# RWKV phase: layer-norm statistics moved from the vector engine to accumulating scalar-engine passes, with the variance finished on GpSimd

A Trainium2 kernel in raw Bass, reviewed for correctness before it was run.

## The reference

~~~python
import numpy as np
import jax
import jax.numpy as jnp
def _softmax(x, axis=-1):
    return jax.nn.softmax(x, axis=axis)
def _gelu(x):
    return jax.nn.gelu(x, approximate=True)
def _silu(x):
    return jax.nn.silu(x)
def _sigmoid(x):
    return jax.nn.sigmoid(x)
def _layernorm(x, axis=-1, eps=1e-05):
    m = jnp.mean(x, axis=axis, keepdims=True)
    v = jnp.var(x, axis=axis, keepdims=True)
    return (x - m) / jnp.sqrt(v + eps)
def _scatter_add(tgt, idx, src, axis=0):
    return tgt.at[idx].add(src)
def _segment_sum(src, seg, n):
    return jax.ops.segment_sum(src, seg, n)
kernel_name = 'mk_macaron_d2_jaxref_r8_de8af8'
def setup_inputs(seed: int=0):
    np.random.seed(seed)
    _w = jnp.asarray
    def _L0_attn_setup():
        import jax, jax.numpy as jnp
        import numpy as np
        B, TT, C, H, T = (4, 512, 128, 16, 128)
        K = C // H
        HEAD_DIV = 8.0
        EPS = 1e-05
        LAYER_ID, N_LAYER = (12, 24)
        key = jax.random.key(seed)
        ks = jax.random.split(key, 8)
        r01 = LAYER_ID / (N_LAYER - 1)
        r1a0 = 1.0 - LAYER_ID / N_LAYER
        ddd = (jnp.arange(C, dtype=jnp.float32) / C).reshape(1, 1, C)
        h = jnp.arange(H, dtype=jnp.float32)
        scale = 0.02
        return {'xq': jax.random.normal(ks[0], (B, TT, C), jnp.float32), 'time_mix_k': ddd ** r1a0, 'time_mix_v': ddd ** r1a0 + 0.3 * r01, 'time_mix_r': ddd ** (0.5 * r1a0), 'time_mix_g': ddd ** (0.5 * r1a0), 'time_decay': -8.0 + 7.0 * (h / (H - 1)) ** (0.7 + 1.3 * r01), 'time_faaaa': r01 * (1.0 - h / (H - 1)), 'W_r': jax.random.normal(ks[1], (C, C), jnp.float32) * scale, 'W_k': jax.random.normal(ks[2], (C, C), jnp.float32) * scale, 'W_v': jax.random.normal(ks[3], (C, C), jnp.float32) * scale, 'W_g': jax.random.normal(ks[4], (C, C), jnp.float32) * scale, 'W_o': jax.random.normal(ks[5], (C, C), jnp.float32) * scale, 'ln_w': jnp.ones((C,), jnp.float32), 'ln_b': jnp.zeros((C,), jnp.float32)}
    _L0_attn_in = _L0_attn_setup()
    def _L0_ffn_setup():
        import jax, jax.numpy as jnp
        import numpy as np
        B, S, H = (2, 128, 128)
        E, F = (8, 512)
        GATE_TEMP = 0.1
        key = jax.random.key(seed)
        ks = jax.random.split(key, 6)
        s_h = 1.0 / np.sqrt(H)
        s_f = 1.0 / np.sqrt(F)
        return {'hidden_states': jax.random.normal(ks[0], (B, S, H), dtype=jnp.float32), 'w_router': jax.random.normal(ks[1], (H, E), dtype=jnp.float32) * s_h, 'w_gating': jax.random.normal(ks[2], (H, E), dtype=jnp.float32) * s_h, 'w_gate': jax.random.normal(ks[3], (E, H, F), dtype=jnp.float32) * s_h, 'w_up': jax.random.normal(ks[4], (E, H, F), dtype=jnp.float32) * s_h, 'w_down': jax.random.normal(ks[5], (E, F, H), dtype=jnp.float32) * s_f}
    _L0_ffn_in = _L0_ffn_setup()
    def _L1_attn_setup():
        import jax, jax.numpy as jnp
        import numpy as np
        D_MODEL = 128
        NUM_HEADS = 16
        D_K = D_MODEL // NUM_HEADS
        B, S = (4, 256)
        key = jax.random.key(seed)
        k1, k2, k3 = jax.random.split(key, 3)
        x = jax.random.normal(k1, (B, S, D_MODEL), dtype=jnp.float32)
        w_qkv = jax.random.normal(k2, (3, NUM_HEADS, D_K, D_MODEL), dtype=jnp.float32) / np.sqrt(D_MODEL)
        w_o = jax.random.normal(k3, (D_MODEL, D_MODEL), dtype=jnp.float32) / np.sqrt(D_MODEL)
        return {'x': x, 'w_qkv': w_qkv, 'w_o': w_o}
    _L1_attn_in = _L1_attn_setup()
    def _L1_ffn_setup():
        import jax, jax.numpy as jnp
        import numpy as np
        B, S, D, E = (2, 256, 128, 8)
        key = jax.random.key(seed)
        ks = jax.random.split(key, 5)
        x = jax.random.normal(ks[0], (B, S, D), dtype=jnp.float32)
        router_w = jax.random.normal(ks[1], (E, D), dtype=jnp.float32) * 0.02
        router_b = jnp.zeros((E,), dtype=jnp.float32)
        expert_w = jax.random.normal(ks[2], (E, D, D), dtype=jnp.float32) * 0.02
        expert_b = jnp.zeros((E, D), dtype=jnp.float32)
        return {'x': x, 'router_w': router_w, 'router_b': router_b, 'expert_w': expert_w, 'expert_b': expert_b}
    _L1_ffn_in = _L1_ffn_setup()
    _d = {'L0_attn_xq': _L0_attn_in['xq'], 'L0_attn_time_mix_k': _L0_attn_in['time_mix_k'], 'L0_attn_time_mix_v': _L0_attn_in['time_mix_v'], 'L0_attn_time_mix_r': _L0_attn_in['time_mix_r'], 'L0_attn_time_mix_g': _L0_attn_in['time_mix_g'], 'L0_attn_time_decay': _L0_attn_in['time_decay'], 'L0_attn_time_faaaa': _L0_attn_in['time_faaaa'], 'L0_attn_W_r': _L0_attn_in['W_r'], 'L0_attn_W_k': _L0_attn_in['W_k'], 'L0_attn_W_v': _L0_attn_in['W_v'], 'L0_attn_W_g': _L0_attn_in['W_g'], 'L0_attn_W_o': _L0_attn_in['W_o'], 'L0_attn_ln_w': _L0_attn_in['ln_w'], 'L0_attn_ln_b': _L0_attn_in['ln_b'], 'L0_ffn_w_router': _L0_ffn_in['w_router'], 'L0_ffn_w_gating': _L0_ffn_in['w_gating'], 'L0_ffn_w_gate': _L0_ffn_in['w_gate'], 'L0_ffn_w_up': _L0_ffn_in['w_up'], 'L0_ffn_w_down': _L0_ffn_in['w_down'], 'L1_attn_w_qkv': _L1_attn_in['w_qkv'], 'L1_attn_w_o': _L1_attn_in['w_o'], 'L1_ffn_router_w': _L1_ffn_in['router_w'], 'L1_ffn_router_b': _L1_ffn_in['router_b'], 'L1_ffn_expert_w': _L1_ffn_in['expert_w'], 'L1_ffn_expert_b': _L1_ffn_in['expert_b']}
    _x0 = _d['L0_attn_xq']
    _d['L0_attn_xq'] = jax.random.normal(jax.random.fold_in(jax.random.key(seed), 1), (8, 512, 128), dtype=_x0.dtype)
    del _x0
    return _d
def reference(L0_attn_xq, L0_attn_time_mix_k, L0_attn_time_mix_v, L0_attn_time_mix_r, L0_attn_time_mix_g, L0_attn_time_decay, L0_attn_time_faaaa, L0_attn_W_r, L0_attn_W_k, L0_attn_W_v, L0_attn_W_g, L0_attn_W_o, L0_attn_ln_w, L0_attn_ln_b, L0_ffn_w_router, L0_ffn_w_gating, L0_ffn_w_gate, L0_ffn_w_up, L0_ffn_w_down, L1_attn_w_qkv, L1_attn_w_o, L1_ffn_router_w, L1_ffn_router_b, L1_ffn_expert_w, L1_ffn_expert_b):
    def _L0_attn_ref(xq, time_mix_k, time_mix_v, time_mix_r, time_mix_g, time_decay, time_faaaa, W_r, W_k, W_v, W_g, W_o, ln_w, ln_b):
        import jax, jax.numpy as jnp
        import numpy as np
        B, TT, C, H, T = (4, 512, 128, 16, 128)
        K = C // H
        HEAD_DIV = 8.0
        EPS = 1e-05
        LAYER_ID, N_LAYER = (12, 24)
        x = xq
        B_, TT_, C_ = x.shape
        N = TT_ // T
        xx = jnp.pad(x, ((0, 0), (1, 0), (0, 0)))[:, :-1]
        xr = x * time_mix_r + xx * (1 - time_mix_r)
        xk = x * time_mix_k + xx * (1 - time_mix_k)
        xv = x * time_mix_v + xx * (1 - time_mix_v)
        xg = x * time_mix_g + xx * (1 - time_mix_g)
        r = (xr @ W_r.T).reshape(B_, TT_, H, K).transpose(0, 2, 1, 3)
        k = (xk @ W_k.T).reshape(B_, TT_, H, K).transpose(0, 2, 1, 3)
        v = (xv @ W_v.T).reshape(B_, TT_, H, K).transpose(0, 2, 1, 3)
        g = jax.nn.silu(xg @ W_g.T)
        decay = jnp.exp(-jnp.exp(time_decay))
        u = time_faaaa
        ws = decay ** T
        i_idx = jnp.arange(T)
        wb = decay[:, None] ** i_idx
        wk = decay[:, None] ** (T - 1 - i_idx)
        diff = i_idx[:, None] - i_idx[None, :]
        pw = decay[:, None, None] ** jnp.maximum(diff - 1, 0)
        w_mat = jnp.where(diff > 0, pw, 0.0) + jnp.eye(T, dtype=x.dtype) * u[:, None, None]
        rc = r.reshape(B_, H, N, T, K).transpose(2, 0, 1, 3, 4)
        kc = k.reshape(B_, H, N, T, K).transpose(2, 0, 1, 3, 4)
        vc = v.reshape(B_, H, N, T, K).transpose(2, 0, 1, 3, 4)
        s0 = jnp.zeros((B_, H, K, K), x.dtype)
        def step(s, chunk):
            rr, kk, vv = chunk
            att = jnp.einsum('bhik,bhjk->bhij', rr, kk) * w_mat
            out = att @ vv + jnp.einsum('bhik,bhkv->bhiv', rr, s) * wb[None, :, :, None]
            s_new = ws[None, :, None, None] * s + jnp.einsum('bhjk,bhjv->bhkv', kk * wk[None, :, :, None], vv)
            return (s_new, out)
        _, xo = jax.lax.scan(step, s0, (rc, kc, vc))
        xo = xo.transpose(1, 0, 3, 2, 4).reshape(B_, TT_, H, K)
        y = xo / HEAD_DIV
        mu = y.mean(-1, keepdims=True)
        var = y.var(-1, keepdims=True)
        y = (y - mu) / jnp.sqrt(var + EPS)
        y = y * ln_w.reshape(H, K) + ln_b.reshape(H, K)
        y = y.reshape(B_, TT_, C_)
        return y * g @ W_o.T
    def _L0_ffn_ref(hidden_states, w_router, w_gating, w_gate, w_up, w_down):
        import jax, jax.numpy as jnp
        import numpy as np
        B, S, H = (2, 128, 128)
        E, F = (8, 512)
        GATE_TEMP = 0.1
        x = hidden_states
        router_probs = jax.nn.softmax(jnp.einsum('bsh,he->bse', x, w_router), axis=-1)
        gate_weights = jax.nn.softmax(jnp.einsum('bsh,he->bse', x, w_gating) / GATE_TEMP, axis=-1)
        g = jnp.einsum('bsh,ehf->ebsf', x, w_gate)
        u = jnp.einsum('bsh,ehf->ebsf', x, w_up)
        h = jax.nn.silu(g) * u
        expert_out = jnp.einsum('ebsf,efh->ebsh', h, w_down)
        cw = router_probs * gate_weights
        cw = cw / (jnp.sum(cw, axis=-1, keepdims=True) + 1e-09)
        out = jnp.einsum('ebsh,bse->bsh', expert_out, cw)
        return out
    def _L1_attn_ref(x, w_qkv, w_o):
        import jax, jax.numpy as jnp
        import numpy as np
        D_MODEL = 128
        NUM_HEADS = 16
        D_K = D_MODEL // NUM_HEADS
        B, S = (4, 256)
        seq_len = x.shape[-2]
        d_k = w_qkv.shape[-2]
        qkv = jnp.einsum('bsm,qhkm->qbhsk', x, w_qkv)
        Q, K, V = (qkv[0], qkv[1], qkv[2])
        scores = jnp.einsum('bhsk,bhtk->bhst', Q, K) / jnp.sqrt(jnp.asarray(d_k, x.dtype))
        causal = jnp.tril(jnp.ones((seq_len, seq_len), dtype=bool))
        scores = jnp.where(causal, scores, -jnp.inf)
        probs = jax.nn.softmax(scores, axis=-1)
        attn = jnp.einsum('bhst,bhtk->bhsk', probs, V)
        b, h, s, k = attn.shape
        attn_cat = jnp.transpose(attn, (0, 2, 1, 3)).reshape(b, s, h * k)
        return jnp.einsum('bsd,md->bsm', attn_cat, w_o)
    def _L1_ffn_ref(x, router_w, router_b, expert_w, expert_b):
        import jax, jax.numpy as jnp
        import numpy as np
        B, S, D, E = (2, 256, 128, 8)
        logits = jnp.einsum('bsd,ed->bse', x, router_w) + router_b
        probs = jax.nn.softmax(logits, axis=-1)
        weights = jnp.max(probs, axis=-1)
        top1 = jnp.argmax(probs, axis=-1)
        y_all = jnp.einsum('bsd,eod->bseo', x, expert_w) + expert_b
        y = jnp.take_along_axis(y_all, top1[:, :, None, None], axis=2)[:, :, 0, :]
        out = y * weights[:, :, None]
        return out
    x = L0_attn_xq
    x = x + 0.5 * _L0_ffn_ref(_layernorm(x, axis=-1), L0_ffn_w_router, L0_ffn_w_gating, L0_ffn_w_gate, L0_ffn_w_up, L0_ffn_w_down)
    x = x + _L0_attn_ref(_layernorm(x, axis=-1), L0_attn_time_mix_k, L0_attn_time_mix_v, L0_attn_time_mix_r, L0_attn_time_mix_g, L0_attn_time_decay, L0_attn_time_faaaa, L0_attn_W_r, L0_attn_W_k, L0_attn_W_v, L0_attn_W_g, L0_attn_W_o, L0_attn_ln_w, L0_attn_ln_b)
    x = x + 0.5 * _L0_ffn_ref(_layernorm(x, axis=-1), L0_ffn_w_router, L0_ffn_w_gating, L0_ffn_w_gate, L0_ffn_w_up, L0_ffn_w_down)
    x = x + 0.5 * _L1_ffn_ref(_layernorm(x, axis=-1), L1_ffn_router_w, L1_ffn_router_b, L1_ffn_expert_w, L1_ffn_expert_b)
    x = x + _L1_attn_ref(_layernorm(x, axis=-1), L1_attn_w_qkv, L1_attn_w_o)
    x = x + 0.5 * _L1_ffn_ref(_layernorm(x, axis=-1), L1_ffn_router_w, L1_ffn_router_b, L1_ffn_expert_w, L1_ffn_expert_b)
    return x
_drawn_inputs = setup_inputs
def setup_inputs(seed=0):
    import zlib
    import numpy as np
    out = dict(_drawn_inputs(seed))
    spreads = {'L0_attn_ln_w': (1.0, 0.6),
     'L0_attn_ln_b': (0.0, 0.8),
     'L1_ffn_router_b': (0.0, 0.291),
     'L1_ffn_expert_b': (0.0, 0.509)}
    factors = {'L0_attn_time_mix_k': 5.936,
     'L0_attn_time_mix_v': 6.916,
     'L0_attn_time_mix_r': 6.074,
     'L0_attn_time_mix_g': 6.757,
     'L0_attn_time_decay': 3.972,
     'L0_attn_time_faaaa': 8.0}
    for name, (base, spread) in spreads.items():
        noise = np.random.default_rng([zlib.crc32(name.encode()), seed]).standard_normal(out[name].shape)
        drawn = base * np.exp(spread * noise) if base else spread * noise
        out[name] = jnp.asarray(drawn.astype(out[name].dtype))
    for name, factor in factors.items():
        out[name] = (out[name] * factor).astype(out[name].dtype)
    return out
~~~

## The kernel before

This version passed the check below.

Parts that the change does not touch are left out, as marked.

~~~python
from contextlib import ExitStack
import concourse.bass as bass
import numpy as np
from concourse import mybir
F32 = mybir.dt.float32
F16 = mybir.dt.float16
BF16 = mybir.dt.bfloat16
ALU = mybir.AluOpType
ACT = mybir.ActivationFunctionType
AX_X = mybir.AxisListType.X
ds = bass.ds
P = 128
BANK = 512
LN_EPS = 1e-5
GN_EPS = 1e-5
HEAD_DIV = 8.0
GATE_TEMP = 0.1
W_UP = 2.0 ** 6
W_DOWN = 1.0 / W_UP
E_OUT = 2.0 ** 15
M_UP = 2.0 ** 12
M_DOWN = 1.0 / M_UP
NEG_BIG = -1e30
EXP_CAP = 1e30
NB, S, C = 8, 512, 128
SUB = S // P
NS = NB * SUB
E, F = 8, 512
H, K = 16, 8
NG, HG = 4, 4
GC = HG * K
HR = P // HG
PARTS = 4
MAX_ROW = PARTS - 1
FC = F // P
CHUNKS = E * FC
AHEAD = 3
HSLOTS = 4
LEAD = 2 * SUB
XPAD = 16
XW = S + XPAD
R_SCALE = float(1.0 / np.sqrt(np.float32(K)))
PHASES = ("F", "R", "F", "E", "M", "E")
# ... lines 44 to 49 left out
LIN, LIN_N = columns([("mixed", 4 * C), ("wo_r", C), ("experts", E * C), ("router", E), ("q", C), ("k", C), ("v", C), ("wo_m", C)])
COL, COL_N = columns([("mix", 4), ("decay_row", 1), ("ln_w", 1), ("ln_b", 1), ("decay", H), ("bonus", H)])
CON, CON_N = columns([("ident", P), ("logit_scale", LEAD * 2 * E), ("distance", P), ("later", P), ("position", P), ("to_end", 1),
                      ("head_mean", P), ("head_mean16", H), ("same_head", P), ("rev_index", SUB * E), ("row_head", HG), ("max_row", 1),
                      ("v_head", HG * C)])
HALF, HALF_N = columns([("ident", P), ("ones", P), ("k_hi", NG * P), ("k_lo", NG * P),
                        ("q_hi", NG * P), ("q_lo", NG * P), ("pick_expert", E * P)])
HALF_LOADED, EXPERT_ROWS = HALF["k_hi"][0], HALF["pick_expert"][0]
BIG, BIG_N = columns([("ident", P), ("keys_after", P), ("queries_before", P)])
def build(nc, x, ffn_router, ffn_w, lin, col, bias, con, half, big, out):
    with ExitStack() as ctx:
        def sb(name, cols, dt=F32):
            return ctx.enter_context(nc.sbuf_tensor(name, [P, cols], dt))
        def sem(name):
            return ctx.enter_context(nc.semaphore(name))
        psum = ctx.enter_context(nc.psum_tensor("psum", [P, 8 * BANK], F32))
        def bank(i, a=0, b=BANK):
            return psum[:, i * BANK + a:i * BANK + b]
        x_tok = sb("x_tok", NS * C)
        x_hi = sb("x_hi", NB * XW, F16)
        x_lo = sb("x_lo", NB * XW, F16)
        con_sb = sb("con_sb", CON_N)
        half_sb = sb("half_sb", HALF_LOADED, F16)
        big_sb = sb("big_sb", BIG_N, BF16)
        col_sb = sb("col_sb", COL_N)
        neg_half = sb("neg_half", SUB * H)
        gn_eps = sb("gn_eps", 1)
        e_const = sb("e_const", 2 * E)
        raw = sb("raw", LIN_N + E * C + E)
        bias_raw = raw[:, LIN_N:LIN_N + E * C + E]
        ffn_g = [sb(f"ffn_gate_{h}", E * F, F16) for h in ("hi", "lo")]
        ffn_u = [sb(f"ffn_up_{h}", E * F, F16) for h in ("hi", "lo")]
        ffn_d = [sb(f"ffn_down_{h}", E * F, F16) for h in ("hi", "lo")]
        fr_w = [sb(f"fr_{h}", 2 * E, F16) for h in ("hi", "lo")]
        fr_raw = sb("fr_raw", 2 * E)
        ln_stat = sb("ln_stat", SUB * 6)
        ln_mv = sb("ln_mv", SUB * 2)
        ln_var = sb("ln_var", SUB)
        ln_rstd = sb("ln_rstd", SUB)
        ln_neg = sb("ln_neg", SUB)
        minus = sb("minus", P, F16)[:]
        x_norm = sb("x_norm", S)
        SCRATCH = 25928
        scratch = sb("scratch", SCRATCH + S)
        x_halves = scratch[:, SCRATCH:SCRATCH + S].bitcast(F16)
        place, limit = [0], [SCRATCH]
        def carve(cols, dt=F32):
            n = cols if dt == F32 else (cols + 1) // 2
            t = scratch[:, place[0]:place[0] + n]
            place[0] += n
            assert place[0] <= limit[0], (place[0], limit[0])
            return t if dt == F32 else t.bitcast(dt)
        def carve_from(a, b=SCRATCH):
            place[0], limit[0] = a, b
        lg = carve(SUB * 2 * E)
        lg_max = carve(SUB * 2)
        lg_shift = carve(SUB * 2 * E)
        lg_exp = carve(SUB * 2 * E)
        sm_sum = carve(SUB * 2)
        cw_num = carve(SUB * E)
        cw_sum = carve(SUB)
        cw_eps = carve(SUB)
        cw_den = carve(SUB)
        cw_rec = carve(SUB)
        cw_new = carve(SUB * E)
# ... lines 115 to 179 left out
        TILE_W = [S, S - P, S - P]
        probs = [[ffn_g[q][:].bitcast(F32)] + [carve(HG * w) for w in TILE_W[1:]] for q in range(2)]
        v_aug = [w[:].bitcast(F32) for w in ffn_d]
        VAR = 3 * C
# ... lines 184 to 205 left out
        KV, Y, PROJ, ATT = 0, 1, 3, 4
# ... lines 207 to 212 left out
        ident16 = half_("ident")
        def sub(t, s, n=1):
            return t[:, ds(s * P, n * P)]
        def intra(h):
# ... lines 217 to 246 left out
        ROUTE_STEPS = 8
# ... lines 248 to 257 left out
        E_STEPS = 4
# ... lines 259 to 269 left out
        VECTOR_LOWS = 6
        MORE_LOWS = sum(k % 4 != 2 for k in range(VECTOR_LOWS))
# ... lines 272 to 283 left out
        def begin(eng, i):
# ... lines 285 to 291 left out
            if before["kind"] == "R":
                eng.wait_ge(s_rout, NB + 1)
            if before["kind"] == "M":
                eng.wait_ge(s_mout, NB)
# ... lines 296 to 325 left out
        PIECES = [[(0, 0)], [(1, 0)], [(2, 0), (3, 2 * P)]]
        TILES = [(i, r, pieces) for i, pieces in enumerate(PIECES) for r in range(HG)]
        KT = len(TILES)
        UNITS = NB * NG
        QT = 6
        OPENED = 4
# ... lines 332 to 335 left out
        SCORED, USED = KT * NG, 2 * SUB
        @block.sync
        def _(sp):
            def load_x(b):
                sp.dma_start(x_tok[:, b * S:(b + 1) * S], x[:, b * S:(b + 1) * S]).then_inc(s_x[min(b, 2)], 16)
            con_first, half_first = CON["head_mean"][0], HALF["ones"][0]
            load_x(0)
# ... lines 343 to 361 left out
            sp.wait_ge(s_bz, 1)
            sp.dma_start(bias_raw[32:33, :], bias[0:1, :]).then_inc(s_lin, 16)
            sp.dma_start(bias_raw[64:65, :], bias[1:2, :]).then_inc(s_lin, 16)
            sp.wait_ge(s_lin, 48)
            def x_high(n, b):
# ... lines 367 to 440 left out
                        k_load(b + 1, 1)
                        k_load(b + 1, 2)
                        k_load(b + 1, 3)
                    max_rows(u + 2)
                    max_rows(u + 3)
                    if more:
                        max_rows(u + 4)
                    turn_x(4 + (b + 2) // NB, (b + 2) % NB)
            attention()
            turn_x(5, 2)
            for b in range(NB - 1):
                if b + 3 < NB:
                    turn_x(5, b + 3)
                sp.wait_ge(s_eadd, plan[-1]["use"] * NS + SUB * (b + 1) + LEAD)
                sp.dma_start(out[:, b * S:(b + 1) * S], x_tok[:, b * S:(b + 1) * S]).then_inc(s_st, 16)
            for s in range(SUB * (NB - 1), NS):
                sp.wait_ge(s_elast, s - SUB * (NB - 1) + 1)
                sp.dma_start(out[:, s * P:(s + 1) * P], sub(x_tok, s)).then_inc(s_st, 16)
            sp.wait_ge(s_st, 16 * (NB - 1 + SUB))
        @block.gpsimd
        def _(pool):
            def prep_rstd(n):
                pool.wait_ge(s_var, n + SUB)
                pool.tensor_tensor(ln_rstd[:], ln_var[:], neg_half[:, 0:SUB], ALU.pow).then_inc(s_rstd, SUB)
            def x_lower(n):
                pool.wait_ge(s_xhi, n + SUB)
                pool.tensor_tensor(x_halves[:, S:2 * S], x_norm[:], x_halves[:, 0:S], ALU.subtract).then_inc(s_xlo, SUB)
            pool.memset(neg_half[:], -0.5).then_inc(s_pool_const, 1)
            pool.memset(e_const[:], float(np.exp(1.0))).then_inc(s_pool_const, 1)
            pool.memset(by(x_hi[:], NB)[:, :, 0:XPAD], 0.0).then_inc(s_pool_const, 1)
            pool.memset(by(x_lo[:], NB)[:, :, 0:XPAD], 0.0).then_inc(s_pool_const, 1)
            pool.memset(gn_eps[:], GN_EPS).then_inc(s_pool_const, 1)
            pool.wait_ge(s_pool_const, 2)
            def clear_bias():
                pool.wait_ge(s_wlo, 3 * E)
                pool.memset(bias_raw, 0.0).then_inc(s_bz, 1)
            def ffn(ph, start, rest):
                f, n0 = ph["use"], ph["n0"]
                r0, c0, q0 = f * NB, f * NB * CHUNKS, f * NB * E
                def exps(r, q):
                    pool.wait_ge(s_lgs, r + 1)
                    c = slice(q * 2 * E, (q + 1) * 2 * E)
                    pool.tensor_tensor(lg_exp[:, c], e_const[:], lg_shift[:, c], ALU.pow).then_inc(s_exp, 1)
                def h_low(c, k, opening):
                    if low_on_vector(k, opening):
                        return
                    r = k % HSLOTS
                    pool.wait_ge(s_hhi, c + 1)
                    pool.tensor_tensor(h_lo[r], h32[r], h_hi[r], ALU.subtract).then_inc(s_plo, 1)
# ... lines 490 to 526 left out
            def moe(ph):
                n0, use = ph["n0"], ph["use"]
                t0 = use * NS
                def norm(bx):
                    n = n0 + SUB * bx
                    pool.wait_ge(s_rstd, n + SUB)
                    pool.wait_ge(s_xlo, n)
                    for q in range(SUB):
                        ins = pool.tensor_scalar(x_norm[:, q * P:(q + 1) * P], sub(x_tok, SUB * (bx % NB) + q), ln_neg[:, q:q + 1],
                                                 ln_rstd[:, q:q + 1], ALU.add, ALU.mult)
                    ins.then_inc(s_xn, SUB)
                def add(b):
                    pool.wait_ge(s_ez, t0 + SUB * (b + 1) + SUB)
                    pool.tensor_tensor(seq(x_tok, b), seq(x_tok, b), e_z[b % 2], ALU.add).then_inc(s_eadd, SUB)
                if use == 0:
                    begin(pool, ph["i"])
# ... lines 543 to 564 left out
            def rwkv(ph, late=None):
                n0 = ph["n0"]
                def norm(bx):
                    n = n0 + SUB * bx
                    pool.wait_ge(s_rstd, n + SUB)
                    pool.wait_ge(s_xlo, n)
                    for q in range(SUB):
                        ins = pool.tensor_scalar(x_norm[:, q * P:(q + 1) * P], sub(x_tok, SUB * (bx % NB) + q), ln_neg[:, q:q + 1],
                                                 ln_rstd[:, q:q + 1], ALU.add, ALU.mult)
                    ins.then_inc(s_xn, SUB)
                def gn_rstd(b):
                    pool.wait_ge(s_gvar, b + 1)
                    g_var, g_rstd = gn_set(b)[4:6]
                    pool.tensor_tensor(g_rstd, g_var, neg_half[:, 0:SUB * H], ALU.pow).then_inc(s_grstd, 1)
                def gate_low(b):
                    pool.wait_ge(s_yghi, b + 1)
                    pool.tensor_tensor(y_parts[1], gn_set(b)[1], y_parts[0], ALU.subtract).then_inc(s_yglo, 1)
                if late is not None:
                    if late == 8:
                        gate_low(NB - 1)
                    return
                last = NB + 2 if ph["next"] else NB
                begin(pool, ph["i"])
                for b in range(NB):
                    if b + 3 < last:
                        prep_rstd(n0 + SUB * (b + 3))
                        norm(b + 3)
                    if b:
                        gate_low(b - 1)
                    if b + 3 < last:
                        x_lower(n0 + SUB * (b + 3))
                gn_rstd(NB - 1)
            def attention(ph, start, rest):
                n0 = ph["n0"]
                zero = pool.to_reg(0.0)
                def mask(u, g, j):
                    i, at = min(j, 2), 2 * P * (j == SUB - 1)
                    pool.wait_ge(s_mset, 6)
                    pool.wait_ge(s_p2exp, KT * u + HG * (i + 1) + 2)
                    diagonals = by(probs[g % 2][i], HG)[:, :, at:at + P]
                    pool.affine_select(diagonals, diagonals, [[0, HG], [1, P]], ALU.is_ge, zero, base=0, channel_multiplier=-1).then_inc(s_pmask, 1)
                def norm(bx):
                    n = n0 + SUB * bx
                    pool.wait_ge(s_rstd, n + SUB)
                    pool.wait_ge(s_xlo, n)
                    for q in range(SUB):
                        ins = pool.tensor_scalar(x_norm[:, q * P:(q + 1) * P], sub(x_tok, SUB * (bx % NB) + q), ln_neg[:, q:q + 1],
                                                 ln_rstd[:, q:q + 1], ALU.add, ALU.mult)
                    ins.then_inc(s_xn, SUB)
                begin(pool, ph["i"])
                for b in range(NB):
# ... lines 616 to 623 left out
                    prep_rstd(n0 + SUB * b + LEAD)
                    mask(u + 1, 1, 3)
                    norm(b + 2)
                    mask(u + 2, 2, 0)
                    mask(u + 2, 2, 1)
                    mask(u + 2, 2, 2)
                    mask(u + 2, 2, 3)
                    x_lower(n0 + SUB * b + LEAD)
                    mask(u + 3, 3, 0)
                    mask(u + 3, 3, 1)
                    mask(u + 3, 3, 2)
                    mask(u + 3, 3, 3)
            for ph in plan:
                if ph["kind"] == "F":
                    ffn(ph, (1, 2) if ph["i"] == 0 else (), True)
                elif ph["kind"] == "M":
                    attention(ph, 0, True)
                else:
                    dict(E=moe, R=rwkv)[ph["kind"]](ph)
        @block.scalar
        def _(act):
            def prep_xT(n, b, at=6):
                act.wait_ge(s_xT, n + SUB)
                act.activation(xseq(x_hi, b), prep_psum(at), ACT.Copy).then_inc(s_xhi, SUB)
            def x_upper(n):
                act.wait_ge(s_xn, n + SUB)
                if not (isinstance(n, int) and n == LEAD):
                    act.wait_ge(s_xturn, turned(n))
                act.activation(x_halves[:, 0:S], x_norm[:], ACT.Copy).then_inc(s_xhi, SUB)
            def ffn(ph, start, rest):
                f, n0 = ph["use"], ph["n0"]
                r0, c0 = f * NB, f * NB * CHUNKS
                def split_weight(e, t):
                    if t == 0:
                        act.wait_ge(s_wraw[e % 2], 16 * (e // 2 + 1))
                    a = 3 * F * (e % 2) + t * F
                    act.activation((ffn_g, ffn_u, ffn_d)[t][0][:, e * F:(e + 1) * F], raw[:, a:a + F], ACT.Copy, scale=W_UP).then_inc(s_whi, 1)
                def silu(c, k):
                    act.wait_ge(s_g, c + 1)
                    if k >= 2 or f:
                        act.wait_ge(s_h, c - 1)
                    act.activation(gate_act[k % 2], bank(k % 2), ACT.Silu, scale=W_DOWN).then_inc(s_s, 1)
                def h_high(c, k):
                    act.wait_ge(s_h, c + 1)
                    act.wait_ge(s_hfree, c + 1)
                    act.activation(h_hi[k % HSLOTS], h32[k % HSLOTS], ACT.Copy).then_inc(s_hhi, 1)
                def rwkv_rates():
                    act.wait_ge(s_con1, 48)
                    act.activation(w_key, col_("decay"), ACT.Exp).then_inc(s_rexp, 1)
# ... lines 673 to 677 left out
                def rwkv_positions():
                    act.activation(w_key, decay_neg, ACT.Exp, scale=con_("to_end"))
                    act.activation(w_chunk, decay_row, ACT.Exp, scale=float(P))
                    act.activation(w_query, con_("position"), ACT.Exp, scale=decay_row).then_inc(s_rexp, 1)
                def rwkv_weights(j, k):
                    if k == 7 and j < 2:
                        act.wait_ge(s_rset, 5 + j)
                        act.activation(mix_w[j][0], mixed[j], ACT.Copy).then_inc(s_rwhi, 1)
                    if k == 0 and j == 2:
                        act.activation(r_wo[0], raw_("wo_r"), ACT.Copy, scale=W_UP).then_inc(s_rwhi, 1)
                def late_weights(j, k):
                    n = (E * C + E) // 2
                    c = slice(j % 2 * n, j % 2 * n + n)
                    if k == 0 and j < 2:
                        a = LIN["experts"][0] + c.start
                        act.activation(e_w[0][:, c], raw[:, a:a + n], ACT.Copy, scale=W_UP).then_inc(s_ewhi, 1)
                    if k == 0 and j >= 2:
                        act.activation(bias_w[:, c], bias_raw[:, c], ACT.Copy, scale=W_UP).then_inc(s_bhi, 1)
                    if k == 4 and j == 3:
                        act.wait_ge(s_erows_in, 16)
                        act.wait_ge(s_bhi, 2)
                        act.activation(bias_w[0:E, 0:E * C], e_rows[0:E], ACT.Copy, scale=-E_OUT).then_inc(s_erows, 1)
                    if k == 5 and j == 0:
                        a = LIN["q"][0]
                        act.activation(m_w[0], raw[:, a:a + 4 * C], ACT.Copy, scale=W_UP).then_inc(s_mwhi, 1)
                if 1 in start:
                    if f == 0:
                        act.wait_ge(s_fr, 16)
                        act.activation(fr_w[0][:], fr_raw[:], ACT.Copy, scale=W_UP).then_inc(s_frhi, 1)
                    if f == 0:
                        rwkv_rates()
# ... lines 709 to 767 left out
            def moe(ph, start, rest):
                n0, use = ph["n0"], ph["use"]
                t0, b0 = use * NS, use * NB
                def exps(b):
                    act.wait_ge(s_esh, b + 1)
                    act.activation(e_exp, e_shift, ACT.Exp, scale=W_DOWN).then_inc(s_eexp, 1)
                def weights(b, odd):
                    act.wait_ge(s_erec, b + 1)
                    act.activation(e_prob[odd], e_rec, ACT.Copy, scale=0.5 * W_DOWN).then_inc(s_eprob, 1)
                def others(b, odd, at=4):
                    act.wait_ge(s_eoutp, b + 1)
                    if not isinstance(b, int) or b > 1:
                        act.wait_ge(s_ey, SUB * b - SUB)
                    act.activation(e_out[odd][0:E, :], bank(at)[0:E], ACT.Copy, scale=E_OUT).then_inc(s_eout, 1)
                def weigh(t, b, k, odd):
                    act.wait_ge(s_epick, t + 3)
                    act.wait_ge(s_eprob, b + 1)
                    act.wait_ge(s_eadd, SUB * b + SUB)
                    c = slice(k * P, (k + 1) * P)
                    act.activation(e_z[odd][:, c], e_pick[:, c], ACT.Copy, scale=e_prob[odd][:, k:k + 1]).then_inc(s_ez, 1)
                if use == 0 and start:
                    act.wait_ge(s_erows, 3)
# ... lines 790 to 833 left out
            def rwkv(ph, early=None, late=None):
# ... lines 835 to 837 left out
                def high(b, at, ready, loaded, parts, done):
# ... lines 839 to 841 left out
                    else:
                        for g in range(NG):
                            act.wait_ge(loaded[g], 16 * b)
                    act.activation(parts, twice(at), ACT.Copy, scale=W_DOWN).then_inc(done, 1)
                def r_high(b, at=PROJ):
                    high(b, at, s_rp, s_rstk, by(r_parts, PARTS)[:, 0:2], s_rhi)
                def k_high(b, at=PROJ):
                    high(b, at, s_kp, s_krstk, by(kr_parts, PARTS)[:, 0:3:2], s_khi)
                def r_low(b, at=PROJ):
                    act.wait_ge(s_rrest, b + 1)
                    act.activation(r_parts[:, 2 * S:3 * S], bank(at), ACT.Copy, scale=W_DOWN).then_inc(s_rlo, 1)
                def k_low(b, at=PROJ):
                    act.wait_ge(s_krest, b + 1)
                    act.activation(kr_parts[:, S:2 * S], bank(at), ACT.Copy, scale=W_DOWN).then_inc(s_klo, 1)
                def values(u, n, at=KV):
                    act.wait_ge(s_kv, u + 1)
                    act.wait_ge(s_av, u + 1)
                    act.activation(own_columns(n), bank(at, C, 2 * C).rearrange("p (g r c) -> p r g c", g=NG, r=HG), ACT.Copy,
                                   scale=W_DOWN).then_inc(s_vbyh, 1)
                def y_copy(b):
                    act.wait_ge(s_av, SUB * b + 2 * SUB)
                    if not (isinstance(b, int) and (b < 2 or b == NB - 1)):
                        act.wait_ge(s_yglo, b - 1)
                    act.activation(gn_set(b)[1], bank(Y), ACT.Copy, scale=1.0 / HEAD_DIV).then_inc(s_y8, 1)
                def squares(b):
                    if 0 < b < NB - 1:
                        act.wait_ge(s_grb, b)
                    act.activation(gn_set(b)[2], bank(Y), ACT.Square, scale=1.0 / HEAD_DIV).then_inc(s_ysq, 1)
                def gate_silu(b):
                    act.wait_ge(s_gp, b + 1)
                    act.activation(gn_set(b)[3], bank(gn_set(b)[6]), ACT.Silu, scale=W_DOWN).then_inc(s_sg, 1)
                def deviation(b):
                    act.wait_ge(s_gvarp, b + 1)
                    if not (isinstance(b, int) and b == 0):
                        act.wait_ge(s_grstd, b)
                    at, a = gn_set(b)[7]
                    act.activation(gn_set(b)[4], bank(at, a, a + SUB * H), ACT.Sqrt, bias=gn_eps[:]).then_inc(s_gvar, 1)
                def widen_rstd(b):
                    act.wait_ge(s_grstd, b + 1)
                    g_wide, g_rstd = gn_set(b)[2], gn_set(b)[5]
                    act.activation(by(g_wide, SUB * H), over(g_rstd, SUB * H, K), ACT.Copy).then_inc(s_gwide, 1)
                def y_high(b):
                    act.wait_ge(s_yg, b + 1)
                    act.activation(y_parts[0], gn_set(b)[1], ACT.Copy).then_inc(s_yghi, 1)
                if early is not None:
                    if early == 4:
# ... lines 888 to 901 left out
                        k_low(1, 7)
                    return
                if late is not None:
                    if late == 4:
                        widen_rstd(NB - 1)
                    if late == 7:
                        y_high(NB - 1)
                    return
                begin(act, ph["i"])
                def body(b, before, more):
                    u = SUB * b
                    values(u + 2, 2)
                    if more:
                        r_high(b + 1)
                    if before:
                        deviation(b - 1)
                    if more:
                        r_low(b + 1)
                    values(u + 3, 3)
                    if more:
                        values(u + 4, 0)
                    if before:
                        gate_silu(b - 1)
                        widen_rstd(b - 1)
                    if b + 2 < NB:
                        k_high(b + 2)
                    y_copy(b)
                    if more:
                        values(u + 5, 1)
                    if b + 2 < NB:
                        k_low(b + 2)
                    squares(b)
                    if before:
                        y_high(b - 1)
                    if b + 3 < NB + 2:
                        x_upper(n0 + SUB * (b + 3))
                for b in range(NB):
                    body(b, min(b, 2), b < NB - 1)
                ffn(plan[ph["i"] + 1], (1,), False)
                gate_silu(NB - 1)
                ffn(plan[ph["i"] + 1], (2,), False)
            def attention(ph, start, rest):
                n0 = ph["n0"]
                def twice(at):
                    return bank(at).rearrange("p (o c) -> p o c", o=1).to_broadcast([P, 2, S])
                def loaded(stacks, b):
                    for done in stacks:
                        act.wait_ge(done, 16 * b)
                def q_high(b, at=7):
                    act.wait_ge(s_mqp, b + 1)
                    if not (isinstance(b, int) and b == 0):
                        loaded(s_mqst, b)
                    act.activation(by(q_parts, 4)[:, 0:2], twice(at), ACT.Copy, scale=W_DOWN).then_inc(s_mqhi, 1)
                def k_high(b, at=7):
                    act.wait_ge(s_mkp, b + 1)
                    if not (isinstance(b, int) and b == 0):
                        loaded(s_mkst, b)
                    act.activation(by(k_parts, 4)[:, 0:3:2], twice(at), ACT.Copy, scale=W_DOWN).then_inc(s_mkhi, 1)
                def exps(u, g, t, at):
                    i, r, pieces = TILES[t]
                    w = TILE_W[i]
                    act.wait_ge(s_p2, SCORED + KT * u + t + 1)
                    act.wait_ge(s_pvq, SUB * u + pieces[-1][0] + 1)
                    act.activation(probs[g % 2][i][:, r * w:(r + 1) * w], bank(at, 0, w), ACT.Exp, scale=R_SCALE).then_inc(s_p2exp, 1)
                def max_copy(u, before, at):
                    act.wait_ge(s_mTp, u + 1)
                    if before is not None:
                        act.wait_ge(s_mmax[(before[1] - 1) % NG], 16 * (before[0] + (before[1] > 0)))
                    act.activation(max_row[0:HG * SUB, :], bank(at, 0, P)[0:HG * SUB], ACT.Copy, scale=M_DOWN).then_inc(s_mTc, 1)
                def values(u):
                    act.wait_ge(s_pvq, USED + SUB * u + SUB)
                    act.wait_ge(s_ytp, u)
                    act.activation(y_raw, bank(6), ACT.Copy).then_inc(s_yraw, 1)
                def v_copy(b, odd, at):
                    act.wait_ge(s_mvp, b + 1)
                    act.wait_ge(s_pvq, SUB * NG * (b - 1) + USED if not (isinstance(b, int) and b < 2) else USED)
                    act.activation(by(v_aug[odd], SUB * H)[:, :, 0:K], by(bank(at), SUB * H), ACT.Copy, scale=W_DOWN).then_inc(s_mv_in, 1)
                def out_high(b, at=7):
                    act.wait_ge(s_yTp, b + 1)
                    act.wait_ge(s_mop, b + 1)
                    act.activation(yo[0], bank(at), ACT.Copy).then_inc(s_yohi, 1)
                if start == 1:
                    q_high(0, 5)
# ... lines 985 to 1094 left out
        def _(dve):
            def prep_bn(n, s):
                for q in range(SUB):
                    ins = dve.bn_stats(ln_stat[:, 6 * q:6 * q + 6], sub(x_tok, s + q))
                ins.then_inc(s_bn, SUB)
                dve.wait_ge(s_bn, n + SUB)
            def prep_aggr(n, negate=False):
                for q in range(SUB):
                    ins = dve.bn_aggr(ln_mv[:, 2 * q:2 * q + 2], ln_stat[:, 6 * q:6 * q + 6])
# ... lines 1104 to 1353 left out
            def moe(ph, start, rest):
# ... lines 1355 to 1371 left out
                def invert_sum(b):
                    dve.wait_ge(s_eexp, b + 1)
                    dve.tensor_reduce(e_sum, by(e_exp, SUB), AX_X, ALU.add).then_inc(s_estep, 1)
                    step(b, 4)
                    dve.wait_ge(s_eprob, b)
# ... lines 1377 to 1382 left out
                def add_picked(b, k):
                    dve.wait_ge(s_epick, t0 + SUB * b + k + 3)
                    dve.wait_ge(s_eprob, b0 + b + 1)
                    x_sub = sub(x_tok, SUB * b + k)
                    dve.scalar_tensor_tensor(x_sub, e_pick[:, k * P:(k + 1) * P], e_prob[b % 2][:, k:k + 1], x_sub, ALU.mult, ALU.add).then_inc(s_elast, 1)
                def statistics(bx):
                    dve.wait_ge(s_xn, n0 + SUB * bx)
                    prep_aggr(n0 + SUB * bx, True)
                if use == 0 and start:
# ... lines 1392 to 1436 left out
            def rwkv(ph, early=None, late=None):
# ... lines 1438 to 1449 left out
                def new_state(b, n, at=KV):
# ... lines 1451 to 1457 left out
                    dve.wait_ge(s_state, (SUB - 1) * b + n)
                    dve.scalar_tensor_tensor(state[n + 1], state[n], w_chunk, st_new, ALU.mult, ALU.add).then_inc(s_state, 1)
                def weigh(u, n):
                    dve.wait_ge(s_attp, u + 1)
                    dve.wait_ge(s_av, u + 3)
                    dve.tensor_tensor(att[n % 2], psum[:, ATT * BANK:(ATT + HG) * BANK], w_intra, ALU.mult).then_inc(s_attw, 1)
                def variance(b):
                    dve.wait_ge(s_gvarp, b + 1)
                    at, a = gn_set(b)[7]
                    dve.tensor_scalar(gn_set(b)[4], bank(at, a, a + SUB * H), GN_EPS, None, ALU.add).then_inc(s_gvar, 1)
                def inverse(b):
                    dve.wait_ge(s_gvar, b + 1)
# ... lines 1470 to 1476 left out
                def gated(b):
                    y_n, y_g, silu_g = gn_set(b)[0], gn_set(b)[1], gn_set(b)[3]
                    dve.wait_ge(s_yn, b + 1)
                    dve.wait_ge(s_sg, b + 1)
                    dve.scalar_tensor_tensor(y_g, y_n, col_("ln_b"), silu_g, ALU.add, ALU.mult).then_inc(s_yg, 1)
                def add(b):
                    dve.wait_ge(s_rop, b + 1)
                    dve.scalar_tensor_tensor(seq(x_tok, b), bank(gn_set(b)[6]), W_DOWN, seq(x_tok, b), ALU.mult, ALU.add).then_inc(s_rout, 1)
                if early is not None:
                    if early == 5:
                        r_weighed(0, 7)
                    if early == 15:
                        weigh_keys(0, 0, 7)
                    if early == 18:
                        new_state(0, 0, 7)
                    if early == 21:
                        weigh_keys(1, 1, 7)
                    if early == CHUNKS - 1:
                        weigh(0, 0)
                    return
                if late is not None:
                    if late == 6:
                        normed(NB - 1)
                        gated(NB - 1)
                    if late == 12:
                        add(NB - 1)
                    return
                begin(dve, ph["i"])
                def body(b, before, more):
                    static = isinstance(b, int)
                    stats = not static or b + 3 < (NB + 2 if ph["next"] else NB)
                    bx = (b + 3) % NB if static else b + 3
                    u = SUB * b
                    new_state(b, 1)
                    weigh(u + 1, 1)
                    weigh_keys(u + 2, 2)
                    if more:
                        r_weighed(b + 1)
                    new_state(b, 2)
                    if before == 2:
                        add(b - 2)
                    if before:
                        inverse(b - 1)
                    weigh(u + 2, 2)
                    if stats:
                        if static and b + 3 >= NB:
                            dve.wait_ge(s_rout, b + 5 - NB)
                        prep_bn(n0 + SUB * b + SUB * 3, SUB * bx)
                    if more:
                        weigh_keys(u + 4, 0)
                    if stats:
                        dve.wait_ge(s_xn, n0 + SUB * b + SUB * 3)
                    weigh(u + 3, 3)
                    if stats:
                        prep_aggr(n0 + SUB * b + SUB * 3, True)
                    if more:
                        new_state(b + 1, 0)
                        weigh(u + 4, 0)
                    if before:
                        normed(b - 1)
                    if more:
                        weigh_keys(u + 5, 1)
                    if before:
                        gated(b - 1)
                body(0, 0, True)
                body(1, 1, True)
                with dve.Fori(2, NB - 3) as b:
                    body(b, 2, True)
                body(NB - 3, 2, True)
                body(NB - 2, 2, True)
                body(NB - 1, 2, False)
                ffn(plan[ph["i"] + 1], (1,), False)
                variance(NB - 1)
                add(NB - 2)
                ffn(plan[ph["i"] + 1], (3,), False)
                ffn(plan[ph["i"] + 1], (2,), False)
            def attention(ph, start, rest):
                n0 = ph["n0"]
                def q_low(b, at=7):
# ... lines 1556 to 1579 left out
                def spread(n):
                    dve.wait_ge(s_xn, n)
                    prep_aggr(n, True)
                def normalise(u, b, g, odd):
# ... lines 1584 to 1592 left out
                def out_low(b, at=7):
                    dve.wait_ge(s_yohi, b + 1)
                    dve.tensor_tensor(yo[1], bank(at), yo[0], ALU.subtract).then_inc(s_yolo, 1)
                def add(b, at=7):
                    dve.wait_ge(s_mop, b + 2)
                    dve.scalar_tensor_tensor(seq(x_tok, b), bank(at), W_DOWN, seq(x_tok, b), ALU.mult, ALU.add).then_inc(s_mout, 1)
                if start:
                    q_low(0, 5)
# ... lines 1601 to 1686 left out
        def _(pe):
            def prep_transpose(n, at=6):
                pe.wait_ge(s_xn, n + SUB)
                pe.wait_ge(s_xlo, n)
                for q in range(SUB):
# ... lines 1692 to 2422 left out
def shape_constants():
# ... lines 2424 to 2430 left out
    con["rev_index"][:] = np.tile(E - np.arange(E), SUB)
    con["logit_scale"][:] = np.tile(np.repeat([W_DOWN, W_DOWN / GATE_TEMP], E), LEAD)
# ... lines 2433 to 2470 left out
def kernel(**inputs):
# ... lines 2472 to 2475 left out
    for name, a in lay_out({n: np.asarray(a) for n, a in inputs.items()}).items():
        arrays[f"in_{name}_dram"] = np.ascontiguousarray(a)
        args.append(nc.dram_tensor(f"in_{name}_dram", a.shape, mybir.dt.from_np(a.dtype), kind="ExternalInput").ap())
    args.append(nc.dram_tensor("out_dram", (P, NS * C), F32, kind="ExternalOutput").ap())
# ... lines 2480 to 2483 left out
~~~

## The change

During the RWKV phase the vector engine is loaded with state updates and attention weighting, so the layer-norm statistics for the sequence three ahead are taken off it. The scalar engine makes two passes over each 128-token block. A `Copy` scaled by -1/C accumulates the negated mean into `ln_neg`, and a `Square` biased by that mean accumulates the squared deviations into `ln_square`. GpSimd turns those into variance plus epsilon, then takes the inverse root and normalises as before, on the same semaphore counts.

~~~diff
--- before.py
+++ after.py
@@ -86,8 +86,10 @@
         ln_mv = sb("ln_mv", SUB * 2)
         ln_var = sb("ln_var", SUB)
         ln_rstd = sb("ln_rstd", SUB)
         ln_neg = sb("ln_neg", SUB)
+        ln_square = sb("ln_square", SUB)
+        ln_spent = sb("ln_spent", P, F16)
         minus = sb("minus", P, F16)[:]
         x_norm = sb("x_norm", S)
         SCRATCH = 25928
         scratch = sb("scratch", SCRATCH + S)
@@ -461,8 +463,11 @@
         def _(pool):
             def prep_rstd(n):
                 pool.wait_ge(s_var, n + SUB)
                 pool.tensor_tensor(ln_rstd[:], ln_var[:], neg_half[:, 0:SUB], ALU.pow).then_inc(s_rstd, SUB)
+            def prep_var(n):
+                pool.wait_ge(s_mv, n + SUB)
+                pool.tensor_scalar(ln_var[:], ln_square[:], 1.0 / C, LN_EPS, ALU.mult, ALU.add).then_inc(s_var, SUB)
             def x_lower(n):
                 pool.wait_ge(s_xhi, n + SUB)
                 pool.tensor_tensor(x_halves[:, S:2 * S], x_norm[:], x_halves[:, 0:S], ALU.subtract).then_inc(s_xlo, SUB)
             pool.memset(neg_half[:], -0.5).then_inc(s_pool_const, 1)
@@ -586,8 +591,9 @@
                 last = NB + 2 if ph["next"] else NB
                 begin(pool, ph["i"])
                 for b in range(NB):
                     if b + 3 < last:
+                        prep_var(n0 + SUB * (b + 3))
                         prep_rstd(n0 + SUB * (b + 3))
                         norm(b + 3)
                     if b:
                         gate_low(b - 1)
@@ -644,8 +650,19 @@
         def _(act):
             def prep_xT(n, b, at=6):
                 act.wait_ge(s_xT, n + SUB)
                 act.activation(xseq(x_hi, b), prep_psum(at), ACT.Copy).then_inc(s_xhi, SUB)
+            def prep_sums(n, s):
+                act.wait_ge(s_xn, n)
+                for q in range(SUB):
+                    ins = act.activation(ln_spent[:], sub(x_tok, s + q), ACT.Copy, scale=-1.0 / C, accum_out=ln_neg[:, q:q + 1])
+                ins.then_inc(s_bn, SUB)
+            def prep_squares(n, s):
+                act.wait_ge(s_bn, n + SUB)
+                act.wait_ge(s_var, n)
+                for q in range(SUB):
+                    ins = act.activation(ln_spent[:], sub(x_tok, s + q), ACT.Square, bias=ln_neg[:, q:q + 1], accum_out=ln_square[:, q:q + 1])
+                ins.then_inc(s_mv, SUB)
             def x_upper(n):
                 act.wait_ge(s_xn, n + SUB)
                 if not (isinstance(n, int) and n == LEAD):
                     act.wait_ge(s_xturn, turned(n))
@@ -922,8 +939,13 @@
                         values(u + 4, 0)
                     if before:
                         gate_silu(b - 1)
                         widen_rstd(b - 1)
+                    if b + 3 < NB + 2:
+                        if b + 3 >= NB:
+                            act.wait_ge(s_rout, b + 5 - NB)
+                        prep_sums(n0 + SUB * (b + 3), SUB * ((b + 3) % NB))
+                        prep_squares(n0 + SUB * (b + 3), SUB * ((b + 3) % NB))
                     if b + 2 < NB:
                         k_high(b + 2)
                     y_copy(b)
                     if more:
@@ -1502,11 +1524,8 @@
                         add(NB - 1)
                     return
                 begin(dve, ph["i"])
                 def body(b, before, more):
-                    static = isinstance(b, int)
-                    stats = not static or b + 3 < (NB + 2 if ph["next"] else NB)
-                    bx = (b + 3) % NB if static else b + 3
                     u = SUB * b
                     new_state(b, 1)
                     weigh(u + 1, 1)
                     weigh_keys(u + 2, 2)
@@ -1517,19 +1536,11 @@
                         add(b - 2)
                     if before:
                         inverse(b - 1)
                     weigh(u + 2, 2)
-                    if stats:
-                        if static and b + 3 >= NB:
-                            dve.wait_ge(s_rout, b + 5 - NB)
-                        prep_bn(n0 + SUB * b + SUB * 3, SUB * bx)
                     if more:
                         weigh_keys(u + 4, 0)
-                    if stats:
-                        dve.wait_ge(s_xn, n0 + SUB * b + SUB * 3)
                     weigh(u + 3, 3)
-                    if stats:
-                        prep_aggr(n0 + SUB * b + SUB * 3, True)
                     if more:
                         new_state(b + 1, 0)
                         weigh(u + 4, 0)
                     if before:
~~~

## The check

The check is the build for the chip, then a run in the instruction-level simulator with its race detector on. The run must end, and the outputs must be finite and agree with the reference within bounds. The ways it can end:

A. it passes
B. a data race: two accesses to the same memory (SBUF, PSUM or DRAM) that nothing orders, a PSUM bank conflict among them
C. a semaphore race: a wait that different increments can meet, or an increment or clear that is not ordered with a wait and can change what the wait sees
D. deadlock or hang: instructions wait on each other for ever, whether the build finds the cycle, the simulator stops, or the run times out
E. NaN or inf turns up in an output or on the way
F. wrong values: finite, but they differ from the reference by more than the check allows
G. a read of memory that was never written or still holds another tile's data, or an access out of bounds
H. the build refuses the kernel: no space, an operand or instruction that the hardware rules do not allow, or a check of the builder such as low-precision accumulation
I. the chip stops the program with an error

## The review, before the run

**Counts.** `s_bn`, `s_mv` and `s_var` still rise by SUB per sequence. The scalar engine handles `b + 3 < NB + 2`, so b = 0..6. The pool uses `b + 3 < last`, with `last = NB + 2` because an F phase follows R. With n0 as base, both run n from n0+12 to n0+36, seven batches, exactly those removed from the vector engine.

**Semaphores with two incrementers.**
- Entry: `act.wait_ge(s_xn, n)` at n0+12 needs the norm of sequence 2. That norm follows every vector increment of `s_bn`, `s_mv` and `s_var`. The scalar engine's wait for n0+16 on `s_bn` can therefore be met only by its own increment.
- Exit: vector `body(7)` runs `inverse(6)`, which waits for `s_gvar` from `deviation(6)` in scalar `body(7)`. That comes after the last `prep_squares` in scalar `body(6)`. The next F phase's `prep_bn` on the vector engine is thus ordered behind all scalar increments.

**Buffers.**
- `ln_neg`: pool `norm` of the previous batch reads it, and the `s_xn >= n` wait precedes the overwrite. The same-engine read as `bias` is covered by `act.wait_ge(s_bn, n + SUB)`. The pool's later read is covered through `s_mv`.
- `ln_square`: its reader `prep_var` increments `s_var`, and `act.wait_ge(s_var, n)` precedes reuse.
- `ln_var`: the earlier `norm` waited for `s_rstd`, so the previous `prep_rstd` has finished reading. The new value is read only after `s_var`.
- `ln_rstd`: `prep_rstd` follows `s_mv`, which follows the scalar wait on `s_xn`, so the earlier `norm` is finished.
- `x_tok`, sequences 3..7: `begin(act, ...)` should cover the F adds. Its F branch is not shown, but its R and M branches wait for the complete phase.
- `x_tok`, sequences 0 and 1 after R: at b = 5 the wait is `s_rout >= 2`, at b = 6 it is 3. `begin` expects NB+1 for a finished R, so there is one extra increment. If it comes first, these are exactly `add(0)` and `add(1)`; if it comes later, the waits are merely stronger.
- Overwriting `x_tok` in a later `add` depends on later scalar work, so the new reads are finished.

**Deadlock.** Scalar `body(b)` newly waits for `norm(b+2)`, which `x_upper(b+2)` already required at the end of `body(b-1)`. It also waits for adds made in vector bodies 2 and 3. Pool `prep_var(b+3)` waits for the middle of scalar `body(b)`. Its following `gate_low(b-1)` waits for `y_high(b-1)` later in that body, and `y_copy(b)` needs only `gate_low(b-2)`. No cycle appears.

**Numerics.** The mean is subtracted before squaring, so there is no cancellation. The Trainium skill's page on ScalarE activation tables says the accumulator sums fp32 results, so the F16 `ln_spent` only receives discarded values. Squares of a residual stream of a few units stay far from the F16 limit. Scaling by -1/128 is exact, and 1/C plus epsilon matches the reference.

**Space.** The visible allocations come to about 211.3 KB per partition. The Trainium skill's SBUF page gives about 208 KiB usable, which is 212,992 bytes. The addition is 272 bytes and fits, unless hidden allocations use up the remainder of about 1.7 KB.

**Operands.** Here `Copy` has immediates only, `Square` has a [P,1] fp32 bias, and the accumulator outputs are fp32.

**Least trusted place.** `ln_spent` is written by eight activations in a row with no wait between most of them. Nothing reads it, and one in-order engine writes it. The kernel already relies on in-order completion by putting an increment only on the last of four instructions. A detector that insisted on a semaphore for same-engine write-after-write would object here. The second doubt is the unseen F branch of `begin`.

A 71%, B 12%, C 3%, D 3%, E 1%, F 3%, G 1%, H 5%, I 1%

Forecast: A

## The result

The version failed with a data race.

~~~text
RaceCondition: Single-core race (core 0)
WRITE(ln_spent) without proper synchronization with prior op WRITE(ln_spent) which is Activation instruction #587, but this WRITE is only synchronized with Activation instructions through #585.
Prior Instruction I-2935 : ACT Activation wait:S[x_norm_ready]>=44 out=[dt.float16@ln_spent_set:[[128, 128], [1, 128]], dt.float32@ln_neg_set:[[4, 128], [1, 1]]] in=[dt.float32@x_tok_set+1536:[[4096, 128], [1, 128]], 0, -0.0078125, 0] func=ActivationFunctionType.Copy 
Current Instruction I-2936 : ACT Activation out=[dt.float16@ln_spent_set:[[128, 128], [1, 128]], dt.float32@ln_neg_set+1:[[4, 128], [1, 1]]] in=[dt.float32@x_tok_set+1664:[[4096, 128], [1, 128]], 0, -0.0078125, 0] func=ActivationFunctionType.Copy 
~~~

## The repair

A later version passed the same check. Against the failing version:

~~~diff
--- before.py
+++ after.py
@@ -82,19 +82,19 @@
         ffn_d = [sb(f"ffn_down_{h}", E * F, F16) for h in ("hi", "lo")]
         fr_w = [sb(f"fr_{h}", 2 * E, F16) for h in ("hi", "lo")]
         fr_raw = sb("fr_raw", 2 * E)
         ln_stat = sb("ln_stat", SUB * 6)
         ln_mv = sb("ln_mv", SUB * 2)
         ln_var = sb("ln_var", SUB)
         ln_rstd = sb("ln_rstd", SUB)
         ln_neg = sb("ln_neg", SUB)
         ln_square = sb("ln_square", SUB)
-        ln_spent = sb("ln_spent", P, F16)
+        ln_spent = sb("ln_spent", S, F16)
         minus = sb("minus", P, F16)[:]
         x_norm = sb("x_norm", S)
         SCRATCH = 25928
         scratch = sb("scratch", SCRATCH + S)
         x_halves = scratch[:, SCRATCH:SCRATCH + S].bitcast(F16)
         place, limit = [0], [SCRATCH]
         def carve(cols, dt=F32):
             n = cols if dt == F32 else (cols + 1) // 2
             t = scratch[:, place[0]:place[0] + n]
@@ -648,25 +648,25 @@
                     dict(E=moe, R=rwkv)[ph["kind"]](ph)
         @block.scalar
         def _(act):
             def prep_xT(n, b, at=6):
                 act.wait_ge(s_xT, n + SUB)
                 act.activation(xseq(x_hi, b), prep_psum(at), ACT.Copy).then_inc(s_xhi, SUB)
             def prep_sums(n, s):
                 act.wait_ge(s_xn, n)
                 for q in range(SUB):
-                    ins = act.activation(ln_spent[:], sub(x_tok, s + q), ACT.Copy, scale=-1.0 / C, accum_out=ln_neg[:, q:q + 1])
+                    ins = act.activation(ln_spent[:, q * P:(q + 1) * P], sub(x_tok, s + q), ACT.Copy, scale=-1.0 / C, accum_out=ln_neg[:, q:q + 1])
                 ins.then_inc(s_bn, SUB)
             def prep_squares(n, s):
                 act.wait_ge(s_bn, n + SUB)
                 act.wait_ge(s_var, n)
                 for q in range(SUB):
-                    ins = act.activation(ln_spent[:], sub(x_tok, s + q), ACT.Square, bias=ln_neg[:, q:q + 1], accum_out=ln_square[:, q:q + 1])
+                    ins = act.activation(ln_spent[:, q * P:(q + 1) * P], sub(x_tok, s + q), ACT.Square, bias=ln_neg[:, q:q + 1], accum_out=ln_square[:, q:q + 1])
                 ins.then_inc(s_mv, SUB)
             def x_upper(n):
                 act.wait_ge(s_xn, n + SUB)
                 if not (isinstance(n, int) and n == LEAD):
                     act.wait_ge(s_xturn, turned(n))
                 act.activation(x_halves[:, 0:S], x_norm[:], ACT.Copy).then_inc(s_xhi, SUB)
             def ffn(ph, start, rest):
                 f, n0 = ph["use"], ph["n0"]
                 r0, c0 = f * NB, f * NB * CHUNKS
~~~

## Which parts matter

Each of these was run through the same check:

- only the part of the repair at lines 91 to 91 (from `ln_spent = sb("ln_spent", P, F16)`) of the failing version: was refused by the build ("AssertionError: activation free size mismatch: AP[0] has 512 elements per partition, AP[1] has 128 elements per partition /   line 1115, in _: rwkv(ph) /   line 961, in rwkv: body(b, min(b, 2), b < NB - 1)")
- only the part of the repair at lines 657 to 657 (from `ins = act.activation(ln_spent[:], sub(x_tok, s + q), ACT.Copy, scale=-`) of the failing version: was refused by the build ("IndexError: slice (Some(128), Some(256), None) for dimension 1 is out of range [0, 128] for [128, 128] /   line 1115, in _: rwkv(ph) /   line 961, in rwkv: body(b, min(b, 2), b < NB - 1)")
- only the part of the repair at lines 663 to 663 (from `ins = act.activation(ln_spent[:], sub(x_tok, s + q), ACT.Square, bias=`) of the failing version: was refused by the build ("IndexError: slice (Some(128), Some(256), None) for dimension 1 is out of range [0, 128] for [128, 128] /   line 1115, in _: rwkv(ph) /   line 961, in rwkv: body(b, min(b, 2), b < NB - 1)")
- the repair without its part at lines 91 to 91 (from `ln_spent = sb("ln_spent", P, F16)`) of the failing version: was refused by the build ("IndexError: slice (Some(128), Some(256), None) for dimension 1 is out of range [0, 128] for [128, 128] /   line 1115, in _: rwkv(ph) /   line 961, in rwkv: body(b, min(b, 2), b < NB - 1)")
- the repair without its part at lines 657 to 657 (from `ins = act.activation(ln_spent[:], sub(x_tok, s + q), ACT.Copy, scale=-`) of the failing version: was refused by the build ("AssertionError: activation free size mismatch: AP[0] has 512 elements per partition, AP[1] has 128 elements per partition /   line 1115, in _: rwkv(ph) /   line 961, in rwkv: body(b, min(b, 2), b < NB - 1)")
- the repair without its part at lines 663 to 663 (from `ins = act.activation(ln_spent[:], sub(x_tok, s + q), ACT.Square, bias=`) of the failing version: was refused by the build ("AssertionError: activation free size mismatch: AP[0] has 512 elements per partition, AP[1] has 128 elements per partition /   line 1115, in _: rwkv(ph) /   line 961, in rwkv: body(b, min(b, 2), b < NB - 1)")

## Why

The fault is the shared throwaway output of the new scalar-engine passes. `prep_sums` issues four activations, and each one writes the whole of the same buffer:

`ins = act.activation(ln_spent[:], sub(x_tok, s + q), ACT.Copy, scale=-1.0 / C, accum_out=ln_neg[:, q:q + 1])`

`ln_spent` has only `P` = 128 columns, so every `q` covers the same bytes. Only the last of the four carries `.then_inc(s_bn, SUB)`, and there is no wait inside the loop. The accumulator outputs use separate columns of `ln_neg`; the main outputs do not.

The message can be placed exactly. The prior instruction reads `x_tok_set+1536`, and 1536 / 128 = 12 = `SUB * ((0 + 3) % NB)`, so `b` is 0. It waits for `x_norm_ready` >= 44, which is `n0 + 12` with `n0` = 32. Its accumulator goes to `ln_neg` column 0, so `q` is 0. The current instruction reads block 13 (1664 / 128) and writes `ln_neg_set+1`, so `q` is 1.

These are the first two activations of the first `prep_sums` call. The first is Activation #587. The second has no wait of its own, and the engine's earlier waits had ordered it only behind Activation instructions through #585. Both write all 128 columns of `ln_spent`, so the checker reports an unordered write after write. The scalar engine's program order did not count for it as ordering these overlapping writes.

`prep_squares` has the same shape, with four `Square` activations onto `ln_spent[:]` and one increment at the end. The run stopped before reaching it, so no run shows that second race on its own.

The repair widens the buffer, `ln_spent = sb("ln_spent", S, F16)`, and gives each block its own slice, `ln_spent[:, q * P:(q + 1) * P]`, in both loops. Four slices of 128 fill 512 columns without overlap, so the writes of one loop no longer meet. Reuse of the slices is ordered by lines already in the failing version:

- Between the two passes, `act.wait_ge(s_bn, n + SUB)` waits for the increment on the last `Copy`.
- Between `prep_squares` of one trip and `prep_sums` of the next, `act.wait_ge(s_xn, n)` needs the previous batch's `norm`. That follows `prep_rstd`, `prep_var` and the `s_mv` increment on the last `Square`.

The repair has three parts, and all belong to it. Every run of a subset was refused by the build, either with an out-of-range slice on the narrow buffer or with "activation free size mismatch". Those runs show that the parts depend on one another. None of them reached the race check, so they do not show separately which loop races.

The repair truly removes the overlap. No line shown reads `ln_spent`, so the overlap itself never touched a result that anything uses. Keeping one 128-column buffer and putting an increment and a wait between consecutive activations might also satisfy the check; not run.

## On a chip

Probably no harm to the output: no line shown reads `ln_spent`, and the Trainium skill's TensorE page describes the ScalarE queue as strict FIFO. The same-engine hazard measured in the VectorE page of the skill is a read of a fresh result, and `act.wait_ge(s_bn, n + SUB)` already guards the `ln_neg` bias against that. No chip run is shown.

## The review in hindsight

The review found the place and misjudged it. Its buffer list has no entry for `ln_spent`; the buffer appears under Numerics, for its F16 range, and as the least trusted place, with B at 12%.

The step that went wrong is "The kernel already relies on in-order completion by putting an increment only on the last of four instructions." That precedent was assumed to cover overlapping writes. The older loops shown in that form write disjoint destinations: `norm` uses `x_norm[:, q * P:(q + 1) * P]` and `prep_bn` uses `ln_stat[:, 6 * q:6 * q + 6]`. They show that one increment may stand for four separate writes, and nothing about rewriting the same bytes.

The visible code holds the opposite precedent. In `late_weights` the scalar engine writes `bias_w[:, c]` with increments on `s_bhi`, and before it writes `bias_w[0:E, 0:E * C]` again it runs `act.wait_ge(s_bhi, 2)`. That is a wait on the engine's own semaphore before an overlapping write. Setting it beside the bare `ln_spent[:]` loop would have pointed to B.

"Nothing reads it, and one in-order engine writes it" is a sound argument about values, but not about the race detector. The semaphore counts and the other buffer orderings held: the repair left them alone and passed.

## What to carry to other kernels

Treat a throwaway output, such as the main result of an accumulating activation, as a real write: the race detector checks it even if nothing reads it. When a loop puts its increment only on the last instruction, check that the instructions write disjoint slices, because program order on the scalar engine did not satisfy the detector for overlapping writes here. Before taking existing code as a precedent, check that its destinations overlap in the same way.
